# Moving the query RMS scale (inverse square root of the per-head mean square) from GpSimd to a ScalarE square root plus a VectorE reciprocal

A Trainium2 kernel in raw Bass, reviewed for correctness before it was run.

## The reference

~~~python
import numpy as np
import jax
import jax.numpy as jnp
def _softmax(x, axis=-1):
    return jax.nn.softmax(x, axis=axis)
def _gelu(x):
    return jax.nn.gelu(x, approximate=True)
def _silu(x):
    return jax.nn.silu(x)
def _sigmoid(x):
    return jax.nn.sigmoid(x)
def _layernorm(x, axis=-1, eps=1e-05):
    m = jnp.mean(x, axis=axis, keepdims=True)
    v = jnp.var(x, axis=axis, keepdims=True)
    return (x - m) / jnp.sqrt(v + eps)
def _scatter_add(tgt, idx, src, axis=0):
    return tgt.at[idx].add(src)
def _segment_sum(src, seg, n):
    return jax.ops.segment_sum(src, seg, n)
kernel_name = 'mk_seq_postln_d1_jaxref_r8_3d1109'
def setup_inputs(seed: int=0):
    np.random.seed(seed)
    _w = jnp.asarray
    def _L0_attn_setup():
        import jax, jax.numpy as jnp
        import numpy as np
        NUM_HEADS = 16
        CHUNK = 64
        RMS_EPS = 1.1920928955078125e-07
        def _forward(x, w_in, w_out):
            B, S, D = x.shape
            H, hd, C = (NUM_HEADS, D // NUM_HEADS, CHUNK)
            proj = x @ w_in.T
            q, k, v, a, g = jnp.split(proj, 5, axis=-1)
            rs = lambda t: t.reshape(B, S, H, hd)
            q, k, v, a, g = map(rs, (q, k, v, a, g))
            q = q * jax.lax.rsqrt(jnp.mean(q * q, axis=-1, keepdims=True) + RMS_EPS)
            k = jnp.tanh(k)
            a = jnp.clip(jax.nn.sigmoid(a + 2.0), 0.6, 0.9995)
            u = k * v
            NC = S // C
            a_r = a.reshape(B, NC, C, H, hd).transpose(1, 0, 2, 3, 4)
            u_r = u.reshape(B, NC, C, H, hd).transpose(1, 0, 2, 3, 4)
            def step(state, au):
                a_c, u_c = au
                prefix = jnp.cumprod(a_c, axis=1)
                acc = jnp.cumsum(u_c / jnp.maximum(prefix, 1e-06), axis=1)
                states = prefix * (state[:, None] + acc)
                return (states[:, -1], states)
            state0 = jnp.zeros((B, H, hd), dtype=jnp.float32)
            _, mem = jax.lax.scan(step, state0, (a_r, u_r))
            memory = mem.transpose(1, 0, 2, 3, 4).reshape(B, S, H, hd)
            gate = jax.nn.sigmoid(g)
            y = gate * (q * memory) + (1.0 - gate) * v
            return y.reshape(B, S, D) @ w_out.T
        key = jax.random.key(seed)
        k1, k2, k3 = jax.random.split(key, 3)
        B, S, D = (2, 512, 256)
        x = jax.random.normal(k1, (B, S, D), dtype=jnp.float32)
        w_in = jax.random.normal(k2, (5 * D, D), dtype=jnp.float32) * 0.02
        w_out = jax.random.normal(k3, (D, D), dtype=jnp.float32) * 0.02
        return {'x': x, 'w_in': w_in, 'w_out': w_out}
    _L0_attn_in = _L0_attn_setup()
    def _L0_ffn_setup():
        import jax, jax.numpy as jnp
        import numpy as np
        B, S, H = (2, 64, 256)
        E, I, K = (64, 176, 6)
        NS = 2
        SH_I = I * NS
        key = jax.random.key(seed)
        ks = jax.random.split(key, 6)
        s = 0.02
        return {'hidden_states': jax.random.normal(ks[0], (B, S, H), jnp.float32), 'gate_w': jax.random.normal(ks[1], (E, H), jnp.float32) * s, 'experts_w1': jax.random.normal(ks[2], (E, I, H), jnp.float32) * s, 'experts_w2': jax.random.normal(ks[3], (E, H, I), jnp.float32) * s, 'shared_gate_up': jax.random.normal(ks[4], (2 * SH_I, H), jnp.float32) * s, 'shared_down': jax.random.normal(ks[5], (H, SH_I), jnp.float32) * s}
    _L0_ffn_in = _L0_ffn_setup()
    _d = {'L0_attn_x': _L0_attn_in['x'], 'L0_attn_w_in': _L0_attn_in['w_in'], 'L0_attn_w_out': _L0_attn_in['w_out'], 'L0_ffn_gate_w': _L0_ffn_in['gate_w'], 'L0_ffn_experts_w1': _L0_ffn_in['experts_w1'], 'L0_ffn_experts_w2': _L0_ffn_in['experts_w2'], 'L0_ffn_shared_gate_up': _L0_ffn_in['shared_gate_up'], 'L0_ffn_shared_down': _L0_ffn_in['shared_down']}
    _x0 = _d['L0_attn_x']
    _d['L0_attn_x'] = jax.random.normal(jax.random.fold_in(jax.random.key(seed), 1), (4, 256, 256), dtype=_x0.dtype)
    del _x0
    return _d
def reference(L0_attn_x, L0_attn_w_in, L0_attn_w_out, L0_ffn_gate_w, L0_ffn_experts_w1, L0_ffn_experts_w2, L0_ffn_shared_gate_up, L0_ffn_shared_down):
    def _L0_attn_ref(x, w_in, w_out):
        import jax, jax.numpy as jnp
        import numpy as np
        NUM_HEADS = 16
        CHUNK = 64
        RMS_EPS = 1.1920928955078125e-07
        def _forward(x, w_in, w_out):
            B, S, D = x.shape
            H, hd, C = (NUM_HEADS, D // NUM_HEADS, CHUNK)
            proj = x @ w_in.T
            q, k, v, a, g = jnp.split(proj, 5, axis=-1)
            rs = lambda t: t.reshape(B, S, H, hd)
            q, k, v, a, g = map(rs, (q, k, v, a, g))
            q = q * jax.lax.rsqrt(jnp.mean(q * q, axis=-1, keepdims=True) + RMS_EPS)
            k = jnp.tanh(k)
            a = jnp.clip(jax.nn.sigmoid(a + 2.0), 0.6, 0.9995)
            u = k * v
            NC = S // C
            a_r = a.reshape(B, NC, C, H, hd).transpose(1, 0, 2, 3, 4)
            u_r = u.reshape(B, NC, C, H, hd).transpose(1, 0, 2, 3, 4)
            def step(state, au):
                a_c, u_c = au
                prefix = jnp.cumprod(a_c, axis=1)
                acc = jnp.cumsum(u_c / jnp.maximum(prefix, 1e-06), axis=1)
                states = prefix * (state[:, None] + acc)
                return (states[:, -1], states)
            state0 = jnp.zeros((B, H, hd), dtype=jnp.float32)
            _, mem = jax.lax.scan(step, state0, (a_r, u_r))
            memory = mem.transpose(1, 0, 2, 3, 4).reshape(B, S, H, hd)
            gate = jax.nn.sigmoid(g)
            y = gate * (q * memory) + (1.0 - gate) * v
            return y.reshape(B, S, D) @ w_out.T
        return _forward(x, w_in, w_out)
    def _L0_ffn_ref(hidden_states, gate_w, experts_w1, experts_w2, shared_gate_up, shared_down):
        import jax, jax.numpy as jnp
        import numpy as np
        B, S, H = (2, 64, 256)
        E, I, K = (64, 176, 6)
        NS = 2
        SH_I = I * NS
        orig_shape = hidden_states.shape
        x = hidden_states.reshape(-1, orig_shape[-1])
        router_logits = x @ gate_w.T
        probs = jax.nn.softmax(router_logits, axis=-1)
        topk_w, topk_idx = jax.lax.top_k(probs, K)
        topk_w = topk_w / jnp.sum(topk_w, axis=-1, keepdims=True)
        combine = jnp.sum(jax.nn.one_hot(topk_idx, E, dtype=x.dtype) * topk_w[..., None], axis=1)
        h = jax.nn.silu(jnp.einsum('th,eih->tei', x, experts_w1))
        y = jnp.einsum('tei,ehi->teh', h, experts_w2)
        routed_out = jnp.einsum('teh,te->th', y, combine)
        gu = x @ shared_gate_up.T
        g, u = jnp.split(gu, 2, axis=-1)
        shared_out = jax.nn.silu(g) * u @ shared_down.T
        return (routed_out + shared_out).reshape(orig_shape)
    x = L0_attn_x
    x = _layernorm(x + _L0_attn_ref(x, L0_attn_w_in, L0_attn_w_out), axis=-1)
    x = _layernorm(x + _L0_ffn_ref(x, L0_ffn_gate_w, L0_ffn_experts_w1, L0_ffn_experts_w2, L0_ffn_shared_gate_up, L0_ffn_shared_down), axis=-1)
    return x
_drawn_inputs = setup_inputs
def setup_inputs(seed=0):
    import zlib
    import numpy as np
    out = dict(_drawn_inputs(seed))
    spreads = {}
    factors = {'L0_ffn_gate_w': 3.082,
     'L0_ffn_experts_w1': 2.815,
     'L0_ffn_experts_w2': 2.81,
     'L0_ffn_shared_gate_up': 2.845,
     'L0_ffn_shared_down': 2.843}
    for name, (base, spread) in spreads.items():
        noise = np.random.default_rng([zlib.crc32(name.encode()), seed]).standard_normal(out[name].shape)
        drawn = base * np.exp(spread * noise) if base else spread * noise
        out[name] = jnp.asarray(drawn.astype(out[name].dtype))
    for name, factor in factors.items():
        out[name] = (out[name] * factor).astype(out[name].dtype)
    return out
~~~

## The kernel before

This version passed the check below.

Parts that the change does not touch are left out, as marked.

~~~python
from contextlib import ExitStack
import concourse.bass as bass
from concourse import mybir
P = 128
F32 = mybir.dt.float32
BF16 = mybir.dt.bfloat16
U32 = mybir.dt.uint32
I32 = mybir.dt.int32
ALU = mybir.AluOpType
ACT = mybir.ActivationFunctionType
AX_X = mybir.AxisListType.X
B, S, D = 4, 256, 256
T = B * S
TT = T // P
TB = S // P
DC = D // P
HEADS, HD, CHUNK = 16, 16, 64
E, I, K = 64, 176, 6
IH = I // 2
SI = 2 * I
SM = [128, 128, 96]
RMS_EPS, LN_EPS = 1.1920928955078125e-07, 1e-5
RMAX = T // P
NTILE = RMAX * E
DUMMY = NTILE
U = 4
RING = 12
RG = RING // U
SKIP = 2.0 ** 20
MAGIC = 12582912.0
C_ID, C_TRI, C_ONE, C_IOTA, C_TOK = 0, 128, 256, 384, 448
C_HS, C_JB, C_JM, C_TWO, C_EPS, C_HX = 456, 488, 489, 490, 491, 492
C_END = C_HX + 2 * P
QA, QK, QV, QQ, QG = 3, 1, 2, 0, 4
def build(nc, x_tok, x_t, w_in, w_out, gate, w1, w2, gu, down, const, out):
    x1_dram = nc.dram_tensor("x1_rows", [T, D], F32).ap()
    table_dram = nc.dram_tensor("slot_tokens", [NTILE + 1, P], F32).ap()
    y_dram = nc.dram_tensor("slot_results", [(NTILE + 1) * P, D], F32).ap()
    with ExitStack() as ctx:
        def sb(name, shape, dt=F32):
            return ctx.enter_context(nc.sbuf_tensor(name, shape, dt))
        def sem(name):
            return ctx.enter_context(nc.semaphore(name))
        bank = [ctx.enter_context(nc.psum_tensor(f"bank{i}", [P, 512], F32)) for i in range(8)]
        cst = sb("cst", [P, C_END])
        xtok = sb("xtok", [P, TT, D])
        xT = sb("xT", [P, DC, T])
        win = sb("win", [P, DC, 5 * D])
        wout = sb("wout", [P, DC, D])
        gatew = sb("gatew", [P, DC, E])
        guw = sb("guw", [P, DC, 2 * SI])
        downw = sb("downw", [P, 3, D])
        tri = sb("tri", [P, P], BF16)
        ones = sb("ones", [P, P], BF16)
        half = sb("half", [P, S])
        zero = sb("zero", [P, NTILE + 1])
        W = DC * S
        av = [sb(f"av{i}", [P, W]) for i in range(2)]
        kk = [sb(f"kk{i}", [P, W]) for i in range(2)]
        vv = [sb(f"vv{i}", [P, W]) for i in range(2)]
        qq = [sb(f"qq{i}", [P, W]) for i in range(2)]
        gg = [sb(f"gg{i}", [P, W]) for i in range(2)]
        sq = sb("sq", [P, W])
        first = sb("first", [P, W])
        carry = sb("carry", [P, W])
        pref = sb("pref", [P, W])
        rp = sb("rp", [P, W])
        wk = sb("wk", [P, W])
        st = sb("st", [P, W])
        yT = sb("yT", [P, W])
        msq = sb("msq", [HEADS, S])
        rsq = sb("rsq", [HEADS, S])
        res = sb("res", [P, TB, D])
        bst = sb("bst", [P, TB, 6])
        mv = sb("mv", [P, TB, 2])
        ve = sb("ve", [P, TB])
        rstd = sb("rstd", [P, TB])
        x1 = sb("x1", [P, TT, D])
        x1T = sb("x1T", [P, DC, T])
        lg = sb("lg", [P, TT, E])
        top = sb("top", [P, TT, 8])
        topi = sb("topi", [P, TT, 8], U32)
        topf = sb("topf", [P, TT, 8])
        oneh = sb("oneh", [P, TB * K, E])
        prod = sb("prod", [P, TB * K, E])
# ... lines 86 to 124 left out
        NY = 8
        yk = w1r[:, 0:NY * D].rearrange("p (n d) -> p n d", n=NY)
        ident = cst[:, C_ID:C_ID + P]
        loaded = [sem(f"loaded{i}") for i in range(9)]
        LX, LXT, LWIN, LWOUT, LGATE, LGU, LDN, LCST, LDN2 = range(9)
        proj_ready = sem("proj_ready")
        evac = sem("evac")
        sumsq_ready = sem("sumsq_ready")
        msq_ready = sem("msq_ready")
        rsq_ready = sem("rsq_ready")
        qscale_ready = sem("qscale_ready")
        qscale_used = sem("qscale_used")
        y_ready = sem("y_ready")
# ... lines 138 to 202 left out
        def _(sp):
            sp.dma_start(xT[:], x_t.rearrange("(c p) t -> p c t", p=P)).then_inc(loaded[LXT], 16)
            sp.dma_start(win[:], w_in.rearrange("(c p) n -> p c n", p=P)).then_inc(loaded[LWIN], 16)
            sp.dma_start(cst[:], const).then_inc(loaded[LCST], 16)
            sp.dma_start(wout[:], w_out.rearrange("(c p) n -> p c n", p=P)).then_inc(loaded[LWOUT], 16)
            sp.dma_start(xtok[:], x_tok.rearrange("(t p) d -> p t d", p=P)).then_inc(loaded[LX], 16)
            sp.dma_start(gatew[:], gate.rearrange("(c p) n -> p c n", p=P)).then_inc(loaded[LGATE], 16)
            sp.wait_ge(zero_ready, 1)
            sp.dma_start(table_dram.rearrange("a b -> (a b)").rearrange("(p f) -> p f", p=P),
                         zero[:]).then_inc(table_zeroed, 16)
            sp.dma_start(guw[:], gu.rearrange("(c p) n -> p c n", p=P)).then_inc(loaded[LGU], 16)
            sp.dma_start(downw[:, 0:2, :], down[0:2 * P].rearrange("(c p) n -> p c n", p=P)).then_inc(loaded[LDN], 16)
            sp.dma_start(downw[0:SM[2], 2, :], down[2 * P:SI]).then_inc(loaded[LDN2], 16)
            def load_weights(j, u, place, expert):
                sp.dma_start(w1r[:, bass.ds(place * DC * I, DC * I)],
                             w1[bass.ds(expert * P, P), :]).then_inc(w_ready[u], 16)
                sp.dma_start(w2r[:, bass.ds(place * 2 * D, 2 * D)],
                             w2[bass.ds(expert * IH, IH), :]).then_inc(w_ready[u], 16)
            for j in range(RING):
                if j >= U:
                    sp.wait_ge(w_ready[j % U], 32 * (j // U))
                load_weights(j, j % U, j, j)
            for b in range(B):
                sp.wait_ge(x1_ready, b + 1)
                sp.dma_start(x1_dram[b * S:(b + 1) * S].rearrange("(t p) d -> p t d", p=P),
                             x1[:, b * TB:(b + 1) * TB, :]).then_inc(x1_stored, 16)
            sp.wait_ge(meta_ready, 3)
            streamed = sp.value_load(meta[0:1, P + 1:P + 2], min_val=E // U - RG, max_val=P // U - RG)
            with sp.If(streamed > E // U - RG):
                sp.dma_start(y_dram[E * P:].rearrange("(n p) d -> p n d", p=P),
                             zero[:, None, 0:D].broadcast_to([P, NTILE + 1 - E, D])).then_inc(over_zeroed, 16)
                sp.wait_ge(over_zeroed, 16)
            def store_y(g, u):
                sp.wait_ge(y_copied, U * g + u + 1)
                sp.sem_inc(sp_turn, 1)
                tile = sp.value_load(meta[0:1, bass.ds(U * g + u, 1)], min_val=0, max_val=DUMMY)
                sp.dma_start(y_dram[bass.ds(tile * P, P), :], ysb[:, u, :]).then_inc(y_stored[u], 16)
            with sp.Fori(0, streamed) as g:
                for u in range(U):
                    sp.wait_ge(ymm_ready, U * g + u + 1)
                    sp.wait_ge(w_ready[u], 32 * g + 32 * RG)
                    sp.sem_inc(sp_turn, 1)
                    tile = sp.value_load(meta[0:1, bass.ds(U * g + RING + u, 1)], min_val=0, max_val=DUMMY)
                    load_weights(None, u, ring_at(g, u), tile % E)
                    store_y(g, u)
            with sp.Fori(0, RG) as n:
                for u in range(U):
                    store_y(streamed + n, u)
            for t in range(TT):
                sp.wait_ge(fin_ready, t + 1)
                sp.dma_start(out[t * P:(t + 1) * P, :], x1[:, t, :]).then_inc(out_stored, 16)
            sp.wait_ge(out_stored, 16 * TT)
        @block.gpsimd
        def _(pool):
            nc.gpsimd.memset(zero[:], 0.0).then_inc(zero_ready, 1)
            nc.gpsimd.memset(half[:], -0.5).then_inc(half_ready, 1)
            pool.wait_ge(half_ready, 1)
            for t in range(B + 3):
                if t < B:
                    pool.wait_ge(msq_ready, t + 1)
                    if t > 0:
                        pool.wait_ge(qscale_ready, t)
                    nc.gpsimd.tensor_tensor(rsq[:], msq[:], half[0:HEADS, :], ALU.pow).then_inc(rsq_ready, 1)
                if 0 <= t - 1 < B:
                    pool.wait_ge(var_ready, t)
                    if t > 1:
                        pool.wait_ge(x1_ready, t - 1)
                    nc.gpsimd.tensor_tensor(rstd[:], ve[:], half[:, 0:TB], ALU.pow).then_inc(rstd_ready, 1)
                if 0 <= t - 3 < B:
                    b = t - 3
                    pool.wait_ge(slot_ready, b + 1)
                    if b == 0:
                        pool.wait_ge(table_zeroed, 16)
                        pool.wait_ge(loaded[LCST], 16)
                    for n in range(b * TB * K, (b + 1) * TB * K):
                        t_ = n // K
                        nc.gpsimd.indirect_dma_start(
                            table_dram.rearrange("a b -> (a b)").rearrange("(n o) -> n o", o=1),
                            bass.IndirectOffsetOnAxis(ap=slot[:, n:n + 1], axis=0),
                            cst[:, C_TOK + t_:C_TOK + t_ + 1], None).then_inc(scattered, 16)
            pool.wait_ge(tid_ready, 2)
            pool.wait_ge(scattered, 16 * TT * K)
            nc.gpsimd.indirect_dma_start(trow[:], None, table_dram,
                                         bass.IndirectOffsetOnAxis(ap=tidu[:, 0:1], axis=0)).then_inc(rows_ready, 16)
            pool.wait_ge(meta_ready, 3)
            last_group = pool.value_load(meta[0:1, P:P + 1], min_val=E // U - 1, max_val=P // U - 1)
            pool.wait_ge(gidx_ready, 1)
            pool.wait_ge(x1_stored, 16 * B)
            def gather(g, off):
                u = off % U
                if off >= U:
                    pool.wait_ge(xg_ready[u], 16 * (g + off // U))
                    pool.sem_inc(pool_turn, 1)
                nc.gpsimd.tensor_copy(gcur[:, u:u + 1], gidx[:, bass.ds(U * g + off, 1)]).then_inc(gcur_ready, 1)
                wait_from(pool, xt_ready, U * g, off - 3)
                pool.wait_ge(gcur_ready, U * g + off + 1)
                pool.sem_inc(pool_turn, 1)
                nc.gpsimd.indirect_dma_start(xg[:, u, :], None, x1_dram,
                                             bass.IndirectOffsetOnAxis(ap=gcur[:, u:u + 1], axis=0)
                                             ).then_inc(xg_ready[u], 16)
            for u in range(U):
                gather(0, u)
            with pool.Fori(0, last_group) as g:
                for u in range(U, 2 * U):
                    gather(g, u)
            for u in range(U):
                pool.wait_ge(y_stored[u], 16 * last_group + 16)
            pool.sem_inc(pool_turn, 1)
            with pool.If(last_group > E // U - 1):
                pool.wait_ge(slot_over_ready, 1)
                for n in range(TT * K):
                    if n >= 1:
                        pool.wait_ge(over_used, n)
                    nc.gpsimd.indirect_dma_start(ysb[:, 0, :], None, y_dram,
                                                 bass.IndirectOffsetOnAxis(ap=slot_over[:, n:n + 1], axis=0),
                                                 bounds_check=(NTILE + 1) * P - 1, oob_is_err=False
                                                 ).then_inc(over_ready, 16)
                pool.wait_ge(over_used, TT * K)
            for n in range(TT * K):
                if n >= NY:
                    pool.wait_ge(yk_used, n - NY + 1)
                nc.gpsimd.indirect_dma_start(yk[:, n % NY, :], None, y_dram[0:E * P],
                                             bass.IndirectOffsetOnAxis(ap=slot[:, n:n + 1], axis=0),
                                             bounds_check=E * P - 1, oob_is_err=False
                                             ).then_inc(yk_ready[n % NY], 16)
        @block.scalar
        def _(act):
            act.wait_ge(loaded[LCST], 16)
            for t in range(B + 2):
                if t < B:
                    i = t % 2
                    if t >= 2:
                        act.wait_ge(y_ready, t - 1)
                    act.wait_ge(proj_ready, 5 * t + 1)
                    nc.scalar.activation(av[i][:], bank[QA][:], ACT.Sigmoid, bias=cst[:, C_TWO:C_TWO + 1]).then_inc(evac, 1)
                    act.wait_ge(proj_ready, 5 * t + 2)
                    nc.scalar.activation(kk[i][:], bank[QK][:], ACT.Tanh).then_inc(evac, 1)
                    act.wait_ge(proj_ready, 5 * t + 3)
                    nc.scalar.activation(vv[i][:], bank[QV][:], ACT.Copy).then_inc(evac, 1)
                    act.wait_ge(proj_ready, 5 * t + 4)
                    if t > 0:
                        act.wait_ge(sumsq_ready, t)
                    nc.scalar.activation(sq[:], bank[QQ][:], ACT.Square).then_inc(evac, 1)
                    nc.scalar.activation(qq[i][:], bank[QQ][:], ACT.Copy).then_inc(evac, 1)
                    act.wait_ge(proj_ready, 5 * t + 5)
                    nc.scalar.activation(gg[i][:], bank[QG][:], ACT.Sigmoid).then_inc(evac, 1)
                if 0 <= t - 2 < B:
                    b = t - 2
                    act.wait_ge(x1t_ready, b + 1)
                    nc.scalar.activation(x1T[:, :, b * S:(b + 1) * S],
                                         bank[7][:].rearrange("p (c t) -> p c t", c=DC), ACT.Copy).then_inc(x1t_copied, 1)
            act.wait_ge(mask_ready, B)
            nc.scalar.activation(ex[:], lg[:], ACT.Exp).then_inc(exp_ready, 1)
            nc.scalar.activation(et[:], top[:], ACT.Exp).then_inc(exp_ready, 1)
            for n in range(6):
                m = SM[n // 2]
                act.wait_ge(sh_gu_ready, 2 * n + 1)
                if n >= 2:
                    act.wait_ge(sh_h_ready, n - 1)
                nc.scalar.activation(sg[n % 2][0:m, :], bank[n % 2][0:m, :], ACT.Silu).then_inc(sh_silu_ready, 1)
            act.wait_ge(meta_ready, 3)
            last_group = act.value_load(meta[0:1, P:P + 1], min_val=E // U - 1, max_val=P // U - 1)
            def silu(g, off):
                u = off % U
                act.wait_ge(h_ready, U * g + off + 1)
                wait_from(act, ht_ready, U * g, off - 3)
                nc.scalar.activation(hs[:, u, :], bank[2 + u % 2][:, 0:I], ACT.Silu).then_inc(silu_ready, 1)
            def keep_y(g, off):
                u = off % U
                act.wait_ge(ymm_ready, U * g + off + 1)
                if not isinstance(g, int) or g + off // U > 0:
                    act.wait_ge(y_stored[u], 16 * (g + off // U))
                nc.scalar.activation(ysb[:, u, :], bank[6 + u % 2][:, 0:D], ACT.Copy).then_inc(y_copied, 1)
            for s in range(U):
                if s >= 1:
                    silu(0, s - 1)
                if s >= 3:
                    keep_y(0, s - 3)
            with act.Fori(0, last_group) as g:
                for s in range(U, 2 * U):
                    silu(g, s - 1)
                    keep_y(g, s - 3)
            silu(last_group, U - 1)
            for s in range(U, U + 3):
                keep_y(last_group, s - 3)
            for t in range(TT):
                act.wait_ge(fvar_ready, t + 1)
                nc.scalar.activation(sden[:, t:t + 1], sden[:, t:t + 1], ACT.Sqrt,
                                     bias=cst[:, C_EPS:C_EPS + 1]).then_inc(fstd_ready, 1)
        @block.tensor
        def _(pe):
            mm, tp = nc.tensor.matmul, nc.tensor.transpose
            pe.wait_ge(loaded[LXT], 16)
            pe.wait_ge(loaded[LWIN], 16)
            for t in range(B + 3):
                if 0 <= t - 3 < B:
                    b = t - 3
                    pe.wait_ge(mask_ready, b + 1)
                    if b == 0:
                        pe.wait_ge(tri_ready, 2)
# ... lines 403 to 428 left out
                if t < B:
# ... lines 430 to 433 left out
                    for c in range(DC):
                        last = mm(bank[6][0:HEADS, 0:S], cst[:, C_HS + c * HEADS:C_HS + (c + 1) * HEADS],
                                  sq[:, c * S:(c + 1) * S], start=(c == 0), stop=(c == DC - 1))
                    last.then_inc(sumsq_ready, 1)
                if 0 <= t - 1 < B:
                    b = t - 1
# ... lines 440 to 460 left out
                if t < B:
                    pe.wait_ge(rsq_ready, t + 1)
                    for c in range(DC):
                        last = mm(bank[6][:, c * S:(c + 1) * S], cst[0:HEADS, C_HX + c * P:C_HX + (c + 1) * P],
                                  rsq[:], start=True, stop=True)
                    last.then_inc(qscale_ready, 1)
            pe.wait_ge(rank_used, B)
            for k in range(TT):
# ... lines 469 to 533 left out
                last.then_inc(ymm_ready, 1)
            for s in range(U):
                turn_x(0, s)
                if s >= 1:
                    up(0, s - 1)
                if s >= 2:
                    turn_h(0, s - 2)
                if s >= 3:
                    down_(0, s - 3)
            with pe.Fori(0, last_group) as g:
                for s in range(U, 2 * U):
                    turn_x(g, s)
                    up(g, s - 1)
                    turn_h(g, s - 2)
                    down_(g, s - 3)
            up(last_group, U - 1)
            turn_h(last_group, U - 2)
            down_(last_group, U - 3)
            turn_h(last_group, U - 1)
            down_(last_group, U - 2)
            down_(last_group, U - 1)
        @block.vector
        def _(dve):
            v = nc.vector
            steps = [0]
            def link(ins):
                steps[0] += 1
                ins.then_inc(dstep, 1)
                dve.wait_ge(dstep, steps[0])
            grid = "p (c n s) -> p c n s"
            link(v.memset(first[:], 0.0))
            link(v.memset(carry[:], 1.0))
            link(v.memset(carry[:].rearrange(grid, c=DC, s=CHUNK)[:, :, 0, 0:1], 0.0))
            dve.wait_ge(loaded[LCST], 16)
            v.tensor_copy(tri[:], cst[:, C_TRI:C_TRI + P]).then_inc(tri_ready, 1)
            v.tensor_copy(ones[:], cst[:, C_ONE:C_ONE + P]).then_inc(tri_ready, 1)
            def recurrence(b):
                i = b % 2
                a, k_, v_, q_, g_ = av[i], kk[i], vv[i], qq[i], gg[i]
                starts = a[:].rearrange("p (n s) -> p n s", s=CHUNK)[:, :, 0]
                dve.wait_ge(evac, 6 * b + 1)
                link(v.tensor_scalar(a[:], a[:], 0.6, 0.9995, ALU.max, ALU.min))
                link(v.tensor_copy(first[:].rearrange("p (n s) -> p n s", s=CHUNK)[:, :, 0], starts))
                link(v.memset(starts, 0.0))
                link(v.tensor_tensor_scan(pref[:], a[:], first[:], 0.0, ALU.mult, ALU.add))
                link(v.tensor_scalar(rp[:], pref[:], 1e-6, None, ALU.max))
                link(v.reciprocal(rp[:], rp[:]))
                dve.wait_ge(evac, 6 * b + 3)
                link(v.tensor_tensor(wk[:], k_[:], v_[:], ALU.mult))
                link(v.tensor_tensor(wk[:], wk[:], rp[:], ALU.mult))
                link(v.tensor_copy(carry[:].rearrange(grid, c=DC, s=CHUNK)[:, :, 1:, 0],
                                   pref[:].rearrange(grid, c=DC, s=CHUNK)[:, :, 0:S // CHUNK - 1, CHUNK - 1]))
                link(v.tensor_tensor_scan(st[:], carry[:], wk[:], 0.0, ALU.mult, ALU.add))
                dve.wait_ge(sumsq_ready, b + 1)
                v.tensor_scalar(msq[:], bank[6][0:HEADS, 0:S], RMS_EPS, None, ALU.add).then_inc(msq_ready, 1)
                link(v.tensor_tensor(st[:], pref[:], st[:], ALU.mult))
                dve.wait_ge(evac, 6 * b + 5)
                dve.wait_ge(qscale_ready, b + 1)
                v.tensor_tensor(wk[:], q_[:], bank[6][:], ALU.mult).then_inc(qscale_used, 1)
                dve.wait_ge(qscale_used, b + 1)
                link(v.tensor_tensor(wk[:], wk[:], st[:], ALU.mult))
                link(v.tensor_tensor(wk[:], wk[:], v_[:], ALU.subtract))
                dve.wait_ge(evac, 6 * b + 6)
                link(v.tensor_tensor(wk[:], wk[:], g_[:], ALU.mult))
                if b > 0:
                    dve.wait_ge(attn_ready, b)
                v.tensor_tensor(yT[:], wk[:], v_[:], ALU.add).then_inc(y_ready, 1)
            def norm(b):
                dve.wait_ge(attn_ready, b + 1)
                dve.wait_ge(loaded[LX], 16)
                link(v.tensor_tensor(res[:], bank[7][:].rearrange("p (t d) -> p t d", t=TB),
                                     xtok[:, b * TB:(b + 1) * TB, :], ALU.add))
                for i in range(TB):
                    link(v.bn_stats(bst[:, i, :], res[:, i, :]))
                for i in range(TB):
                    link(v.bn_aggr(mv[:, i, :], bst[:, i, :]))
                v.tensor_scalar(ve[:], mv[:, :, 1], LN_EPS, None, ALU.add).then_inc(var_ready, 1)
                dve.wait_ge(rstd_ready, b + 1)
                for i in range(TB):
                    ins = v.tensor_scalar(x1[:, b * TB + i, :], res[:, i, :], mv[:, i, 0:1], rstd[:, i:i + 1],
                                          ALU.subtract, ALU.mult)
                    if i < TB - 1:
                        link(ins)
                ins.then_inc(x1_ready, 1)
            def choose(b):
                dve.wait_ge(logit_ready, b + 1)
                t0, t1 = b * TB, (b + 1) * TB
                link(v.tensor_copy(lg[:, t0:t1, :], bank[5][:, 0:TB * E].rearrange("p (t e) -> p t e", t=TB)))
                for t in range(t0, t1):
                    link(v.max(top[:, t, :], lg[:, t, :]))
                for t in range(t0, t1):
                    link(v.max_index(topi[:, t, :], top[:, t, :], lg[:, t, :]))
                link(v.tensor_copy(topf[:, t0:t1, :], topi[:, t0:t1, :]))
                for i, t in enumerate(range(t0, t1)):
                    link(v.tensor_tensor(oneh[:, i * K:(i + 1) * K, :],
                                         cst[:, None, C_IOTA:C_IOTA + E].broadcast_to([P, K, E]),
                                         topf[:, t, 0:K, None].broadcast_to([P, K, E]), ALU.is_equal))
                for i, t in enumerate(range(t0, t1)):
                    link(v.tensor_scalar(lg[:, t, :], lg[:, t, :], top[:, t, 0:1], None, ALU.subtract))
                    link(v.tensor_copy(mmx[:, i:i + 1], top[:, t, 0:1]))
                    link(v.tensor_scalar(top[:, t, :], top[:, t, :], mmx[:, i:i + 1], None, ALU.subtract))
                for i, t in enumerate(range(t0, t1)):
                    with nc.allow_low_precision(reason="zeros and ones are exact in bfloat16"):
                        link(v.tensor_reduce(mask[:, t, :],
                                             oneh[:, i * K:(i + 1) * K, :].rearrange("p k e -> p e k"),
                                             AX_X, ALU.add))
                v.memset(mmx[:], 0.0).then_inc(mask_ready, 1)
                dve.wait_ge(mask_ready, b + 1)
            def place(b):
                t0, t1 = b * TB, (b + 1) * TB
                dve.wait_ge(rank_ready, b + 1)
                for i in range(TB):
                    ins = v.tensor_tensor(prod[:, i * K:(i + 1) * K, :], oneh[:, i * K:(i + 1) * K, :],
                                          bank[5][:, None, 128 + i * E:128 + (i + 1) * E].broadcast_to([P, K, E]),
                                          ALU.mult)
                    if i < TB - 1:
                        link(ins)
                ins.then_inc(rank_used, 1)
                dve.wait_ge(rank_used, b + 1)
                link(v.tensor_reduce(rsel[:], prod[:], AX_X, ALU.add))
                link(v.tensor_scalar(rfl[:], rsel[:], 1.0 / P, -63.5 / P, ALU.mult, ALU.add))
                link(v.tensor_scalar(rfl[:], rfl[:], MAGIC, -MAGIC, ALU.add, ALU.add))
                link(v.scalar_tensor_tensor(sbase[:], rfl[:], float((E - 1) * P), rsel[:], ALU.mult, ALU.add))
                link(v.scalar_tensor_tensor(slotf[:, t0 * K:t1 * K].rearrange("p (t k) -> p t k", k=K),
                                            topf[:, t0:t1, 0:K], float(P),
                                            sbase[:].rearrange("p (t k) -> p t k", k=K), ALU.mult, ALU.add))
                v.tensor_copy(slot[:, t0 * K:t1 * K], slotf[:, t0 * K:t1 * K]).then_inc(slot_ready, 1)
            for t in range(B + 3):
# ... lines 662 to 671 left out
            for r in range(1, RMAX):
                link(v.tensor_scalar(over[:, r - 1, :], cnt[:], float(P * r), None, ALU.is_gt))
            NO = (RMAX - 1) * E
            link(v.tensor_tensor_scan(opre[:], over[:].rearrange("p r e -> p (r e)"), zero[:, 0:NO], 0.0,
                                      ALU.add, ALU.add))
            link(v.tensor_scalar(olt[:], opre[:], cst[:, C_JM:C_JM + 1], None, ALU.is_le))
            link(v.tensor_reduce(osum[:], olt[:], AX_X, ALU.add))
            v.tensor_tensor(tidf[:], osum[:], cst[:, C_JB:C_JB + 1], ALU.add).then_inc(tid_ready, 1)
            dve.wait_ge(tid_ready, 1)
            v.tensor_copy(tidu[:], tidf[:]).then_inc(tid_ready, 1)
            link(v.tensor_scalar(ngf[:], opre[0:1, NO - 1:NO], 1.0 / U, 0.375, ALU.mult, ALU.add))
            link(v.tensor_scalar(ngf[:], ngf[:], MAGIC, -MAGIC, ALU.add, ALU.add))
            v.tensor_scalar(meta[0:1, P:P + 1], ngf[:], float(E // U - 1), None, ALU.add).then_inc(meta_ready, 1)
            v.tensor_scalar(meta[0:1, P + 1:P + 2], ngf[:], float(E // U - RG), None, ALU.add).then_inc(meta_ready, 1)
            dve.wait_ge(trow_ready, 1)
            v.tensor_copy(meta[0:1, 0:P], bank[7][0:1, 0:P]).then_inc(meta_ready, 1)
            dve.wait_ge(exp_ready, 2)
            link(v.tensor_reduce(den[:], ex[:], AX_X, ALU.add))
            link(v.reciprocal(rden[:], den[:]))
            link(v.tensor_tensor(wt[:], et[:, :, 0:K], rden[:, :, None].broadcast_to([P, TT, K]), ALU.mult))
            link(v.tensor_reduce(den[:], wt[:], AX_X, ALU.add))
            link(v.reciprocal(rden[:], den[:]))
            link(v.tensor_tensor(cwt[:], wt[:], rden[:, :, None].broadcast_to([P, TT, K]), ALU.mult))
            link(v.tensor_scalar(later[:], slotf[:], float(E * P), None, ALU.is_lt))
            link(v.scalar_tensor_tensor(slotf[:], later[:], SKIP, slotf[:], ALU.mult, ALU.add))
            v.tensor_copy(slot_over[:], slotf[:]).then_inc(slot_over_ready, 1)
            cw = cwt[:].rearrange("p t k -> p (t k)")
# ... lines 699 to 707 left out
            for t in range(TT):
                bk = 4 if t % 2 == 0 else 6
                dve.wait_ge(sh_y_ready, t + 1)
                dve.wait_ge(x1_stored, 16 * B)
                v.tensor_tensor(x1[:, t, :], x1[:, t, :], bank[bk][:, 0:D], ALU.add).then_inc(sh_y_used, 1)
            dve.wait_ge(rowt_ready, 1)
            v.tensor_copy(gidx[:], bank[7][:, 0:P]).then_inc(gidx_ready, 1)
# ... lines 715 to 717 left out
                u = off % U
                wait_from(dve, h_ready, U * g, off - 3)
                dve.wait_ge(xt_ready, U * g + off + 1)
                v.tensor_copy(xgT[:, u, :], bank[u % 2][:, 0:D]).then_inc(xt_copied, 1)
            def keep_h(g, off):
                u = off % U
                wait_from(dve, ymm_ready, U * g, off - 2)
                dve.wait_ge(ht_ready, U * g + off + 1)
                v.tensor_copy(hT[:, u, :], bank[4 + u % 2][0:IH, 0:2 * P]).then_inc(ht_copied, 1)
            for s in range(U):
                keep_x(0, s)
                if s >= 2:
                    keep_h(0, s - 2)
            with dve.Fori(0, last_group) as g:
                for s in range(U, 2 * U):
                    keep_x(g, s)
                    keep_h(g, s - 2)
            keep_h(last_group, U - 2)
            keep_h(last_group, U - 1)
            dve.wait_ge(sh_y_used, TT)
            with dve.If(last_group > E // U - 1):
                for n in range(TT * K):
                    dve.wait_ge(over_ready, 16 * (n + 1))
                    v.scalar_tensor_tensor(x1[:, n // K, :], ysb[:, 0, :], cwt_over[:, n:n + 1], x1[:, n // K, :],
                                           ALU.mult, ALU.add).then_inc(over_used, 1)
                dve.wait_ge(over_used, TT * K)
            for t in range(TT):
                for k in range(K):
                    n = t * K + k
                    dve.wait_ge(yk_ready[n % NY], 16 * (n // NY + 1))
                    v.scalar_tensor_tensor(x1[:, t, :], yk[:, n % NY, :], cwt[:, t, k:k + 1], x1[:, t, :],
                                           ALU.mult, ALU.add).then_inc(yk_used, 1)
                    dve.wait_ge(yk_used, n + 1)
                link(v.bn_stats(bst[:, 0, :], x1[:, t, :]))
                link(v.bn_aggr(mv[:, 0, :], bst[:, 0, :]))
                v.tensor_copy(sden[:, t:t + 1], mv[:, 0, 1:2]).then_inc(fvar_ready, 1)
                dve.wait_ge(fstd_ready, t + 1)
                link(v.reciprocal(srden[:, t:t + 1], sden[:, t:t + 1]))
                v.tensor_scalar(x1[:, t, :], x1[:, t, :], mv[:, 0, 0:1], srden[:, t:t + 1],
                                ALU.subtract, ALU.mult).then_inc(fin_ready, 1)
def constants():
    import numpy as np
    c = np.zeros((P, C_END), np.float32)
    p = np.arange(P)
    c[:, C_ID:C_ID + P] = np.eye(P)
    c[:, C_TRI:C_TRI + P] = p[:, None] < p[None, :]
    c[:, C_ONE:C_ONE + P] = 1.0
    c[:, C_IOTA:C_IOTA + E] = np.arange(E)
    c[:, C_TOK:C_TOK + TT] = np.arange(TT) * P + p[:, None]
    c[:, C_JB] = np.where(p < E, p, E)
    c[:, C_JM] = p - E
    c[:, C_TWO] = 2.0
    c[:, C_EPS] = LN_EPS
    for n in range(DC):
        head = n * (P // HD) + p // HD
        c[p, C_HS + n * HEADS + head] = 1.0 / HD
        c[head, C_HX + n * P + p] = 1.0
    return c
def kernel(**inputs):
    import numpy as np
    import concourse.bacc as bacc
    from concourse.bass_utils import run_bass_kernel_spmd
    nc = bacc.Bacc("TRN2", target_bir_lowering=False, num_devices=1)
    x = np.ascontiguousarray(inputs["L0_attn_x"]).reshape(T, D)
    w1 = np.asarray(inputs["L0_ffn_experts_w1"])
    w2 = np.asarray(inputs["L0_ffn_experts_w2"])
    arrays = {
        "x_tok": x,
        "x_t": x.T,
        "w_in": np.asarray(inputs["L0_attn_w_in"]).T,
        "w_out": np.asarray(inputs["L0_attn_w_out"]).T,
        "gate": np.asarray(inputs["L0_ffn_gate_w"]).T,
        "w1": w1.reshape(E, I, DC, P).transpose(0, 3, 2, 1).reshape(E * P, DC * I),
        "w2": w2.reshape(E, D, 2, IH).transpose(0, 3, 2, 1).reshape(E * IH, 2 * D),
        "gu": np.asarray(inputs["L0_ffn_shared_gate_up"]).T,
        "down": np.asarray(inputs["L0_ffn_shared_down"]).T,
        "const": constants(),
    }
    arrays = {k: np.ascontiguousarray(a) for k, a in arrays.items()}
    aps = [nc.dram_tensor(k, a.shape, F32, kind="ExternalInput").ap() for k, a in arrays.items()]
    out = nc.dram_tensor("out", [T, D], F32, kind="ExternalOutput").ap()
    build(nc, *aps, out)
    r = run_bass_kernel_spmd(nc, [arrays], core_ids=[0])
    return r.results[0]["out"].reshape(B, S, D)
~~~

## The change

The per-head factor 1/sqrt(mean(q²) + eps) was made in three steps: VectorE added eps out of PSUM, GpSimd raised the result to −0.5, and TensorE spread it over the head dimension. The new version has ScalarE read the sums straight from bank 6 and apply Sqrt with eps as a bias column of the constants. VectorE then takes the reciprocal into `rsq`. GpSimd leaves this chain and keeps the layer-norm `rstd` power and the indirect DMAs.

~~~diff
--- before.py
+++ after.py
@@ -28,9 +28,9 @@
 RG = RING // U
 SKIP = 2.0 ** 20
 MAGIC = 12582912.0
 C_ID, C_TRI, C_ONE, C_IOTA, C_TOK = 0, 128, 256, 384, 448
-C_HS, C_JB, C_JM, C_TWO, C_EPS, C_HX = 456, 488, 489, 490, 491, 492
+C_HS, C_JB, C_JM, C_TWO, C_EPS, C_RMS, C_HX = 456, 488, 489, 490, 491, 492, 493
 C_END = C_HX + 2 * P
 QA, QK, QV, QQ, QG = 3, 1, 2, 0, 4
 def build(nc, x_tok, x_t, w_in, w_out, gate, w1, w2, gu, down, const, out):
     x1_dram = nc.dram_tensor("x1_rows", [T, D], F32).ap()
@@ -257,13 +257,8 @@
             nc.gpsimd.memset(zero[:], 0.0).then_inc(zero_ready, 1)
             nc.gpsimd.memset(half[:], -0.5).then_inc(half_ready, 1)
             pool.wait_ge(half_ready, 1)
             for t in range(B + 3):
-                if t < B:
-                    pool.wait_ge(msq_ready, t + 1)
-                    if t > 0:
-                        pool.wait_ge(qscale_ready, t)
-                    nc.gpsimd.tensor_tensor(rsq[:], msq[:], half[0:HEADS, :], ALU.pow).then_inc(rsq_ready, 1)
                 if 0 <= t - 1 < B:
                     pool.wait_ge(var_ready, t)
                     if t > 1:
                         pool.wait_ge(x1_ready, t - 1)
@@ -345,8 +340,13 @@
                     nc.scalar.activation(sq[:], bank[QQ][:], ACT.Square).then_inc(evac, 1)
                     nc.scalar.activation(qq[i][:], bank[QQ][:], ACT.Copy).then_inc(evac, 1)
                     act.wait_ge(proj_ready, 5 * t + 5)
                     nc.scalar.activation(gg[i][:], bank[QG][:], ACT.Sigmoid).then_inc(evac, 1)
+                    act.wait_ge(sumsq_ready, t + 1)
+                    if t > 0:
+                        act.wait_ge(rsq_ready, t)
+                    nc.scalar.activation(msq[:], bank[6][0:HEADS, 0:S], ACT.Sqrt,
+                                         bias=cst[0:HEADS, C_RMS:C_RMS + 1]).then_inc(msq_ready, 1)
                 if 0 <= t - 2 < B:
                     b = t - 2
                     act.wait_ge(x1t_ready, b + 1)
                     nc.scalar.activation(x1T[:, :, b * S:(b + 1) * S],
@@ -583,10 +583,12 @@
                 link(v.tensor_tensor(wk[:], wk[:], rp[:], ALU.mult))
                 link(v.tensor_copy(carry[:].rearrange(grid, c=DC, s=CHUNK)[:, :, 1:, 0],
                                    pref[:].rearrange(grid, c=DC, s=CHUNK)[:, :, 0:S // CHUNK - 1, CHUNK - 1]))
                 link(v.tensor_tensor_scan(st[:], carry[:], wk[:], 0.0, ALU.mult, ALU.add))
-                dve.wait_ge(sumsq_ready, b + 1)
-                v.tensor_scalar(msq[:], bank[6][0:HEADS, 0:S], RMS_EPS, None, ALU.add).then_inc(msq_ready, 1)
+                dve.wait_ge(msq_ready, b + 1)
+                if b > 0:
+                    dve.wait_ge(qscale_ready, b)
+                v.reciprocal(rsq[:], msq[:]).then_inc(rsq_ready, 1)
                 link(v.tensor_tensor(st[:], pref[:], st[:], ALU.mult))
                 dve.wait_ge(evac, 6 * b + 5)
                 dve.wait_ge(qscale_ready, b + 1)
                 v.tensor_tensor(wk[:], q_[:], bank[6][:], ALU.mult).then_inc(qscale_used, 1)
@@ -767,8 +769,9 @@
     c[:, C_JB] = np.where(p < E, p, E)
     c[:, C_JM] = p - E
     c[:, C_TWO] = 2.0
     c[:, C_EPS] = LN_EPS
+    c[:, C_RMS] = RMS_EPS
     for n in range(DC):
         head = n * (P // HD) + p // HD
         c[p, C_HS + n * HEADS + head] = 1.0 / HD
         c[head, C_HX + n * P + p] = 1.0
~~~

## The check

The check is the build for the chip, then a run in the instruction-level simulator with its race detector on. The run must end, and the outputs must be finite and agree with the reference within bounds. The ways it can end:

A. it passes
B. a data race: two accesses to the same memory (SBUF, PSUM or DRAM) that nothing orders, a PSUM bank conflict among them
C. a semaphore race: a wait that different increments can meet, or an increment or clear that is not ordered with a wait and can change what the wait sees
D. deadlock or hang: instructions wait on each other for ever, whether the build finds the cycle, the simulator stops, or the run times out
E. NaN or inf turns up in an output or on the way
F. wrong values: finite, but they differ from the reference by more than the check allows
G. a read of memory that was never written or still holds another tile's data, or an access out of bounds
H. the build refuses the kernel: no space, an operand or instruction that the hardware rules do not allow, or a check of the builder such as low-precision accumulation
I. the chip stops the program with an error

## The review, before the run

**Deadlock, the first risk.** ScalarE now stops inside step t at `act.wait_ge(sumsq_ready, t + 1)`, ahead of its `x1T` copy for block t−2. If TensorE needed that copy (`x1t_copied`) before issuing sumsq(t), the two would wait on each other from t=2.

Part of the TensorE loop is left out, so its order has to be inferred.
- In the old code GpSimd ran rsq(t) before rstd(t−1). VectorE therefore finished `recurrence(t)`, with its `qscale_ready` wait, before `norm(t-1)`.
- So x1 transposes of block t−1 cannot precede qscale(t) in TensorE step t. They come in the next step as block t−2, and must precede attn(t−1), which reuses bank 7.
- They therefore sit before sumsq, and they wait on `x1_ready`, not on the ScalarE copy.
- The logits, and attn's reuse of bank 7, do need `x1t_copied`. The gap before sumsq has 26 lines, about right for the rest of rank, the projections and the transposes. The gap after attn begins has 21 lines, about right for attn plus logits.

On that reading sumsq(t) never waits on the copy. This is the place that deserves the least trust.

The rest of the chain closes. Sumsq(t) needs Square(t), issued earlier on ScalarE, and bank 6 released by `qscale_used` of recurrence(t−1). Sqrt(t) needs `rsq_ready` ≥ t, also from recurrence(t−1). Qscale(t) needs `rsq_ready` ≥ t+1, which needs `msq_ready` ≥ t+1 from Sqrt(t). At t=0 the chain is Square, sumsq, Sqrt, reciprocal, qscale, with no back edge.

**Bank 6.** TensorE writes the sums and ScalarE reads after `sumsq_ready`. The qscale overwrite is ordered after that read through `msq_ready`, the VectorE reciprocal and `pe.wait_ge(rsq_ready, t + 1)`. VectorE reads bank 6 only after `qscale_ready`. The next sumsq follows the `qscale_used` release, as before. No two engines touch the bank together.

**`msq`, a single buffer.** ScalarE overwrites it at t>0 only after `act.wait_ge(rsq_ready, t)`, when reciprocal(t−1) has finished reading. VectorE reads after `dve.wait_ge(msq_ready, b + 1)`.

**`rsq`, a single buffer.** VectorE overwrites it after `dve.wait_ge(qscale_ready, b)`, when qscale(b−1) has finished reading. TensorE reads after `rsq_ready`.

**Counts over B = 4.** `msq_ready` gets 4 increments, all from ScalarE. `rsq_ready` gets 4, all from VectorE. Each step needs the other's previous step, so neither runs ahead, and no semaphore has two producers. `evac` remains six per block because Sqrt increments `msq_ready` instead.

**Orderings lost with GpSimd.** `rstd` still has `var_ready` and `x1_ready`; the scatters keep `slot_ready`, `table_zeroed` and `loaded[LCST]`. The `half` memset is still awaited. VectorE still receives GpSimd's progress through `rstd_ready`, so its use of `zero` is as ordered as before.

**Constants.** `C_RMS` = 492 is a free column and `C_HX` moves to 493, giving `C_END` = 749. The SBUF tensor, the host array and both `C_HX` slices use the names, so all shift together. Byte offset 1972 is a multiple of 4, which fp32 operands require. ScalarE waits on `loaded[LCST]` before using the bias. The extra space is 4 bytes per partition before any padding.

**Operands.** ScalarE may read PSUM; input, bias and output all start at partition 0 with 16 partitions. The Sqrt-with-bias form is already used for `sden`. Sqrt switches activation table sets inside the loop, which costs time only.

**Numerics.** `C_HS` already holds 1/16, so Sqrt gives sqrt(mean + eps), at least about 3.45e-4, and the reciprocal is finite. The Trainium skill page "ScalarE: Activation LUTs" measures sqrt at up to 58 ULP, roughly 7e-6 relative at worst. That could flip a near-tied top-6 choice only very rarely.

Chances: A 88%, B 2%, C 1%, D 5%, E 0.5%, F 2%, G 0.5%, H 1%, I 0%.
Forecast: A

## The result

The version passed the check.

## Which parts matter

Each of these was run through the same check:

- the change without its part at lines 261 to 265 (from `if t < B:`) of the kernel before: failed with a data race ("RaceCondition: Single-core race (core 0) / WRITE(rsq) without proper synchronization with prior op WRITE(rsq) which is DVE instruction #16, but this WRITE is only synchronized with DVE instructions through #0. / Prior Instruction I-2176 : DVE Reciprocal wait:S[msq_ready]>=1 out=[dt.float32@rsq_set:[[256, 16], [1, 256]]] in=[dt.float32@msq_set:[[256, 16], [1, 256]]]  update:S[rsq_ready]++1")
- the change without its part at lines 349 to 349 (from `if 0 <= t - 2 < B:`) of the kernel before: deadlocked ("DeadlockException: Deadlock detected! / simulate(): machine quiescent with 46 timeline(s) still parked — deadlock: /   core 0 I-1247: parked on SemWait { wait: SyncWait { sync_type: semaphore, id: 109, ant_name: Some("proj_ready"), wait_mode: sem_ge_imm, wait_value: Some(6), wait_reg: None }, receive_overhead_ns: 8 }")
- the change without its part at lines 587 to 588 (from `dve.wait_ge(sumsq_ready, b + 1)`) of the kernel before: failed with a data race ("PsumBankConflict: PSUM bank conflict (core 0): DVE READ(bank6) and the earlier Activation READ(bank6) both use PSUM bank 6, partitions 0-31, and nothing orders them: the earlier instruction is Activation instruction #7 and engine DVE is only synchronized with Activation instructions through #4. Two engines may not access one 2048-byte PSUM bank within the same 32-partition quadrant at the same time, reads included and whether or not their bytes overlap (here partitions 0-15 on Activation and 0-15 on DVE): the bank is one single-ported RAM per partition a")

## Why

The scale chain is now one line of hand-offs: sums (TensorE), square root (ScalarE), reciprocal (VectorE), spread (TensorE). Each arrow has its own semaphore with one producer. The runs with a part left out each leave one engine's share of the move undone.

**Bank 6.** TensorE's sums end with `last.then_inc(sumsq_ready, 1)`, and ScalarE reads them after `act.wait_ge(sumsq_ready, t + 1)`. VectorE no longer reads the sums. It reads `msq` after `dve.wait_ge(msq_ready, b + 1)`, and TensorE overwrites the sums only after `pe.wait_ge(rsq_ready, t + 1)`.

The small slip here is leaving VectorE's old read in place; the run that did so kept both old lines and had no reciprocal. It failed with a PSUM bank conflict between two reads: VectorE was ordered only through ScalarE instruction #4, and the conflicting read was #7. Counting `av`, `kk`, `vv`, `sq`, `qq`, `gg` and Sqrt in step 0 makes #4 the Square and #7 the new Sqrt. Waiting for `sumsq_ready` puts both readers after the sums but does not order them with each other.

**One writer of `rsq`.** VectorE's `v.reciprocal(rsq[:], msq[:])` is the only writer left. Keeping GpSimd's block was run, and it failed with a race on two writes of `rsq`, the earlier being the reciprocal that waits for `msq_ready` ≥ 1. The kept GpSimd block waits for the same value in its first step, so one increment would release both.

**A producer for `msq_ready`.** Without the ScalarE part the run deadlocked with a timeline parked on `proj_ready` ≥ 6. In code order, ScalarE finishes step 0 without the Sqrt and comes to `act.wait_ge(proj_ready, 5 * t + 1)`, which asks for 6 at t=1.

TensorE in step 0 issues the sums and then comes to `pe.wait_ge(rsq_ready, t + 1)`. VectorE in `recurrence(0)` comes to `dve.wait_ge(msq_ready, b + 1)`, ahead of the reciprocal that would raise `rsq_ready`. With no increment of `msq_ready`, VectorE holds TensorE, and TensorE does not reach the second projections if they stand in step 1. Their lines are left out, but the parked value 6 fits.

**Single buffers over four blocks.** `msq` is guarded by `act.wait_ge(rsq_ready, t)` and `rsq` by `dve.wait_ge(qscale_ready, b)`. Both guards look redundant in code order. `recurrence(b-1)` already waited for `qscale_ready` ≥ b. The sums of block t follow TensorE's own wait for `rsq_ready` ≥ t. Dropping either guard was not run.

**ScalarE order.** The Sqrt stands before the `x1T` copy of block t−2, so a sums matmul that needed that copy would close a cycle. The pass shows that no such cycle exists in the full program. Moving the Sqrt elsewhere was not run.

**Counts.** The Sqrt raises `msq_ready` and not `evac`, so `6 * b + 1` to `6 * b + 6` keep their meaning.

**Constants.** `C_RMS` takes 492 and `C_HX` 493. Every printed slice and the host array use the names, so the shift is consistent.

**Numbers.** The outputs agreed within the bounds. The runs do not show how much margin remains, or how near any top-6 choice lies to a tie.

## On a chip

A simulator pass leaves open how accurate the chip's square root is on these inputs, and so whether a near-tied expert choice flips. This rests on the Trainium skill's page "ScalarE: Activation LUTs", which gives sqrt a loose generation budget of 65536 ULP and a measured maximum of 58 ULP over [1, 2) only. How the simulator models Sqrt is not shown.

## The review in hindsight

The forecast was right. What decided it was following the value across three engines: "Sqrt(t) needs `rsq_ready` ≥ t, also from recurrence(t−1)" and "The qscale overwrite is ordered after that read through `msq_ready`, the VectorE reciprocal and `pe.wait_ge(rsq_ready, t + 1)`". No run dropped either ordering by itself; the deadlock without the ScalarE part fits the dependence of `rsq_ready` on `msq_ready`. It also named the TensorE order as the least trusted place and marked it as inferred from lines that are left out.

There is one real flaw, in the numerics. It used "up to 58 ULP, roughly 7e-6 relative at worst", but that measurement covers inputs in [1, 2). Here q sums 256 products of unit-variance inputs with weights of scale 0.02, so the mean square is about 256 × 0.0004 = 0.1, below that interval. The figure is not a bound for these inputs, so calling flips very rare had less support than it seemed.

## What to carry to other kernels

When a step moves from one engine to another, remove the old writer and the old reader together with adding the new ones. In the three runs here, a half left behind or left out became a write race, a PSUM bank conflict between two reads, or a deadlock. Two engines released by the same semaphore value are not ordered with each other by that wait, and in one PSUM bank and quadrant even two unordered reads from different engines can conflict. When an activation function replaces another computation, check that a quoted error was measured on the range the inputs really take.
